# A change to a kernel

A Trainium2 kernel in raw Bass. Each change is traced through the code before it is run; then its result is given, and at the end why.

## The inputs

From the reference program:

~~~python
kernel_name = 'mk_decoder_preln_d1_seqx_r4_e64f81'
~~~

The reference program's inputs, by name, type and shape:

~~~text
x: float32 [8, 256, 512]
ctx_2048: float32 [8, 256, 512]
L0_attn_Wq: float32 [512, 512]
L0_attn_Wk: float32 [512, 128]
L0_attn_Wv: float32 [512, 128]
L0_attn_Wo: float32 [512, 512]
L0_xattn_ssm_kernel: float32 [32, 512]
L0_xattn_D: float32 [32]
L0_ffn_w_gate: float32 [2048, 512]
L0_ffn_w_up: float32 [2048, 512]
L0_ffn_w_down: float32 [512, 2048]
L0_ffn_subln_weight: float32 [2048]
~~~

## The kernel

This version passes the check below. Parts that the changes do not touch are left out, as marked.

~~~python
from contextlib import ExitStack
import concourse.bass as bass
from concourse import mybir
ALU = mybir.AluOpType
ACT = mybir.ActivationFunctionType
AX = mybir.AxisListType
BF16 = mybir.dt.bfloat16
F32 = mybir.dt.float32
F32R = mybir.dt.float32r
I32 = mybir.dt.int32
P = 128
B, T, C = 8, 256, 512
TT = T // P
CK = C // P
HKV, G, DH = 4, 4, 32
HQ = HKV * G
NV = TT * HKV
H2, HD = 32, 8
L = C
LB = L // P
PAIRS = HD * (HD + 1) // 2
WIDE = 64
CW = HD + HD // 2
SHIFTS = 3
EW = CW
KROW = 640
FF = 2048
NT = B * TT
WCH = 12
PIECES = WCH * FF // C
LN_EPS, RMS_EPS, SUB_EPS, Q_EPS = 1e-5, 1.1920929e-07, 1e-6, 1e-5
RSQRT_GUESS = float(0x5F3759DF)
MAGIC = 12582912.0
class Signal:
    def __init__(self, sem, per):
        self.sem, self.per = sem, per
    def at(self, turn, n):
        return turn * self.per + n
def wait(eng, signal, turn, n):
    eng.wait_ge(signal.sem, signal.at(turn, n))
def apart(eng):
    eng.nop(nofuse=True)
def some(n):
    return not isinstance(n, int) or n > 0
def spread(ap, n):
    return ap[:, :, None].broadcast_to([ap.shape[0], ap.shape[1], n])
def attention(nc, ctx, m, x, xt, ctxt, wq, wv, wo, ssm, dskip, wall, krows):
    def sb(name, shape, dt=F32):
        return ctx.enter_context(nc.sbuf_tensor(name, shape, dt))
    def sig(name, per=1):
        return Signal(ctx.enter_context(nc.semaphore(name)), per)
    NH = HKV + HQ
# ... lines 53 to 77 left out
    SB, MB, OB, TB = m.ps[:, 0:2, :], m.ps[:, 2:4, :], m.ps[:, 4:6, :], m.ps[:, 6:8, :]
# ... lines 79 to 101 left out
    def score(n):
        return n // 2 % HKV, n % 2, n // (2 * HKV)
# ... lines 104 to 106 left out
        def next_rows(i):
            wait(sp, s_q, i, 2)
            sp.dma_start(xt_s, xt[bass.ds(i + 1, 1)].rearrange("o p k t -> (o p) k t")).then_inc(d_xt.sem, 16)
        def spread_q(i):
            wait(sp, s_qhi, i, 2)
            wait(sp, s_qlo, i, 2)
            for kv in range(HKV):
                for row in range(4):
                    sp.dma_start(qx[row * DH:(row + 1) * DH, kv, :], qpart[row % 2][kv * DH:(kv + 1) * DH, :]
                                 ).then_inc(d_qx[kv].sem, 16)
# ... lines 117 to 158 left out
    def _(pe):
        def column_sums(bank, w, done):
            for k in range(CK):
                mm = pe.matmul(bank, m.ones[:], w[:, k, :], start=(k == 0), stop=(k == CK - 1))
            mm.then_inc(done.sem, 1)
        def v(i, t, rows=xt_s):
            if t == 0 and rows is xt_s:
# ... lines 166 to 171 left out
            if t == TT - 1:
                mm.then_inc(s_v.sem, 1)
        def q(i, t, k, rows=xt_s):
            mm = pe.matmul(MB[:, t, :], rows[:, k, t * P:(t + 1) * P], wq_s[:, k, :],
                           start=(k == 0), stop=(k == CK - 1))
            if k == CK - 1:
                mm.then_inc(s_q.sem, 1)
        def q_transpose(i, after=True):
            wait(pe, s_klo, i, 1)
            for t in range(TT):
                wait(pe, s_qn, i, t + 1)
                if after and t == 0:
                    wait(pe, s_q2e, i - 2, 1)
                for k in range(CK):
                    mm = pe.transpose(TB[:, t, k * P:(k + 1) * P], qn[:, t, k * P:(k + 1) * P], m.ident[:])
                mm.then_inc(s_qt.sem, 1)
        def k_transpose(i):
            for kv in range(HKV):
                for t in range(TT):
                    mm = pe.transpose(MB[:, kv // 2, (kv % 2 * TT + t) * P:(kv % 2 * TT + t + 1) * P],
                                      kparts[:, t * HKV + kv, :, :, :].rearrange("p a b d -> p (a b d)"), m.ident[:])
                if kv % 2 == 1:
                    mm.then_inc(s_kt.sem, 1)
        def scores(i, n):
            kv, s, gp = score(n)
# ... lines 197 to 204 left out
        def q2_transpose(i, t, has_next=True):
# ... lines 206 to 212 left out
            for k in range(CK):
                mm = pe.transpose(TB[:, t, k * P:(k + 1) * P], xn2[:, t, k * P:(k + 1) * P], m.ident[:])
            mm.then_inc(s_q2t.sem, 1)
        def sum_weights(i, gp, has_prev):
            wait(pe, s_ps, i, HKV * (gp + 1))
            if gp == 0 and has_prev:
                wait(pe, s_x1, i - 1, 2)
            for kv in range(HKV):
                mm = pe.matmul(weight_bank[gp][kv * DH:(kv + 1) * DH, :], m.ones[:, 0:DH], pts[:, (gp * HKV + kv) % 6, :],
                               start=True, stop=True)
            mm.then_inc(s_den.sem, 1)
        def sum_values(i, gp, s, has_prev):
            if s == 0:
# ... lines 226 to 233 left out
            if s == TT - 1:
                mm.then_inc(s_pv.sem, 1)
        def project(i, k):
            wait(pe, s_y, i, max(k, 1))
            for t in range(TT):
                mm = pe.matmul(OB[:, t, :], yt[:, k, t * P:(t + 1) * P], wo_s[:, k, :],
                               start=(k == 0), stop=(k == CK - 1))
                if k == CK - 1:
                    mm.then_inc(s_wo.sem, 1)
        def turn(i, has_prev=True, has_next=True):
            scores(i, 0)
            scores(i, 1)
            for t in range(TT):
                if has_next:
                    v(i + 1, t)
                scores(i, 2 + t)
            for n in range(TT * CK):
                if has_next:
                    q(i + 1, n // CK, n % CK)
                if n == 6:
                    sum_weights(i, 0, has_prev)
                scores(i, 4 + n)
            scores(i, 12)
            sum_values(i, 0, 0, has_prev)
            scores(i, 13)
            sum_values(i, 0, 1, has_prev)
            scores(i, 14)
            if has_prev:
                q2_transpose(i - 1, 0, has_next)
            scores(i, 15)
            for s in range(TT):
                sum_values(i, 1, s, has_prev)
            sum_weights(i, 1, has_prev)
            if has_next:
                q_transpose(i + 1, after=has_prev)
            if not has_prev:
                pe.wait_ge(d_wo.sem, 16)
            for k in range(2):
                project(i, k)
            if has_next:
                k_transpose(i + 1)
            else:
                pe.wait_ge(c_sum.sem, 1)
                pe.matmul(MB[:, 0, 0:3], m.ones[:], wsum[:], start=True, stop=True).then_inc(c_tot.sem, 1)
            if has_prev:
                q2_transpose(i - 1, 1, has_next)
            for k in range(2, CK):
                project(i, k)
# ... lines 282 to 294 left out
        q_transpose(0, after=False)
# ... lines 296 to 311 left out
    def _(act):
        v = TB[:, 0, 0:TT * P]
        def k_square(i):
            wait(act, s_v, i, 1)
            act.activation(sq[:, :, 0:P], v.rearrange("p (t n) -> p t n", t=TT), ACT.Square).then_inc(s_sq.sem, 1)
        def k_high(i):
            act.copy(kparts[:, :, 0, :, :].bitcast(F32R),
                     v.rearrange("p (n d) -> p n d", d=DH)[:, :, None, :].broadcast_to([P, NV, 2, DH])
                     ).then_inc(s_khi.sem, 1)
        def v_copy(i, first=False):
            if not first:
                wait(act, s_vo, i - 1, 1)
            act.copy(vn.rearrange("p t n -> p (t n)"), v).then_inc(s_vn.sem, 1)
        def q_square(i, t):
            wait(act, s_q, i, t + 1)
            act.activation(sq[:, t, P:P + C], MB[:, t, :], ACT.Square).then_inc(s_sq.sem, 1)
        def qk_out(i):
            def q_high(t):
                wait(act, s_qt, i, t + 1)
                act.copy(qpart[0].rearrange("p (g t) -> p g t", g=G)[:, :, t * P:(t + 1) * P].bitcast(F32R),
                         TB[:, t, :].rearrange("p (k t) -> p k t", k=CK)).then_inc(s_qhi.sem, 1)
# ... lines 333 to 338 left out
        def exponential(i, n):
            kv, s, gp = score(n)
            if n == 0:
                wait(act, s_ks, i, 1)
            wait(act, s_sc, i, n + 1)
            c = s * HKV + kv
            act.activation(pt[:, s, kv, gp * C:(gp + 1) * C], SB[:, n % 2, :],
                           ACT.Exp, scale=kscale[:, c:c + 1]).then_inc(s_e.sem, 1)
        def q2_out(i, t):
            wait(act, s_q2t, i, t + 1)
            act.copy(m.qo.rearrange("p l b n -> p l (b n)")[:, :, bass.ds(i * T + t * P, P)],
                     TB[:, t, :].rearrange("p (k t) -> p k t", k=CK)).then_inc(s_q2e.sem, 1)
# ... lines 351 to 359 left out
        def weight_sums(i):
            for r in range(2):
                act.wait_ge(d_ws[r].sem, i * 16)
                act.activation(wst[:, r, :], wst[:, r, :], ACT.Abs,
                               accum_out=m.wabs[:, bass.ds((i - 1) * 2 + r, 1)]).then_inc(s_abs.sem, 1)
        def turn(i, has_prev=True, has_next=True):
            for n in range(3):
                exponential(i, n)
            if has_next:
                if has_prev:
                    wait(act, s_sso, i - 1, 2)
                k_square(i + 1)
            exponential(i, 3)
            if has_next:
                k_high(i + 1)
            exponential(i, 4)
            if has_next:
                v_copy(i + 1)
            for n in range(5, 8):
                exponential(i, n)
            if has_next:
                q_square(i + 1, 0)
            for n in range(8, 11):
                exponential(i, n)
            if has_next:
                q_square(i + 1, 1)
            for n in range(11, 16):
                exponential(i, n)
            if has_prev:
                q2_out(i - 1, 0)
            if has_next:
                qk_out(i + 1)
            if has_prev:
                q2_out(i - 1, 1)
            if has_next and has_prev:
                weight_sums(i)
            project(i, has_prev)
# ... lines 397 to 410 left out
    def _(dve):
        def row(i, t):
            return m.x[:, bass.ds(t * B + i, 1), :].rearrange("p o c -> p (o c)")
        def layer_norm_stats(i, stats, mv, ve, bn, agg, var):
            apart(dve)
            for t in range(TT):
                nc.vector.bn_stats(stats[:, t, :], row(i, t)).then_inc(bn.sem, 1)
            for t in range(TT):
                wait(dve, bn, i, t + 1)
                apart(dve)
                nc.vector.bn_aggr(mv[:, t, :], stats[:, t, :]).then_inc(agg.sem, 1)
            wait(dve, agg, i, 2)
            nc.vector.tensor_scalar(ve[:], mv[:, :, 1], LN_EPS, None, ALU.add).then_inc(var.sem, 1)
        def rows_var(i, first=False):
            if not first:
                wait(dve, s_rs1, i - 1, 1)
            layer_norm_stats(i, stats, mv, ve1, s_bn1, s_mv1, s_ve1)
            nc.vector.tensor_scalar(ev1[:], mv[:, :, 1], LN_EPS, RMS_EPS, ALU.add, ALU.mult).then_inc(s_ev1.sem, 1)
        def centre(w, sums, summed, done):
            dve.wait_ge(summed.sem, 1)
            nc.vector.scalar_tensor_tensor(w, sums, -1.0 / C, w, ALU.mult, ALU.add).then_inc(done.sem, 1)
        def k_low(i):
            wait(dve, s_khi, i, 1)
            wait(dve, s_vn, i, 1)
            nc.vector.tensor_tensor(kparts[:, :, 1, :, :].bitcast(F32R),
                                    TB[:, 0, 0:TT * P].rearrange("p (n d) -> p n d", d=DH)[:, :, None, :]
                                    .broadcast_to([P, NV, 2, DH]),
                                    kparts[:, :, 0, :, :], ALU.subtract).then_inc(s_klo.sem, 1)
        def qk_sums(i, t, after=False):
            wait(dve, s_sq, i, t + 2)
            if after:
                wait(dve, s_q2e, i - 3, 2)
            nc.vector.tensor_reduce(ssq[:, t, :], sq[:, t, :].rearrange("p (n d) -> p n d", d=DH),
                                    AX.X, ALU.add).then_inc(s_ssq.sem, 1)
        def qk_norms(i):
            wait(dve, s_ssq, i, 2)
# ... lines 447 to 455 left out
            for k in range(3):
# ... lines 457 to 460 left out
                wait(dve, s_nr, i, 3 * k + 4)
                nc.vector.scalar_tensor_tensor(rqk[:], nt, 1.5, rqk[:], ALU.add, ALU.mult).then_inc(s_nr.sem, 1)
        def q_normalise(i):
            wait(dve, s_nr, i, 11)
            for t in range(TT):
                nc.vector.tensor_tensor(qn[:, t, :].rearrange("p (h d) -> p h d", d=DH),
                                        MB[:, t, :].rearrange("p (h d) -> p h d", d=DH),
                                        spread(rqk[:, t, HKV:NH], DH), ALU.mult
                                        ).then_inc(s_qn.sem, 1)
        def k_scales(i, first=False):
            if not first:
                wait(dve, s_e, i - 1, 16)
            nc.vector.tensor_scalar(kscale.rearrange("p (t k) -> p t k", t=TT), rqk[:, :, 0:HKV], 1.0, None, ALU.mult).then_inc(s_ks.sem, 1)
        def q_low(i):
            for t in range(TT):
                low, high = (qp.rearrange("p (g t) -> p g t", g=G)[:, :, t * P:(t + 1) * P]
                             for qp in (qpart[1], qpart[0]))
                wait(dve, s_qhi, i, t + 1)
                nc.vector.tensor_tensor(low.bitcast(F32R), TB[:, t, :].rearrange("p (k t) -> p k t", k=CK), high,
                                        ALU.subtract).then_inc(s_qlo.sem, 1)
        y = yt.rearrange("p g t -> p (g t)")
        pieces = ((0, 0, C), (1, 0, C // 2), (1, C // 2, C))
        def invert_sums(i, n):
            gp, a, b = pieces[n]
            wait(dve, s_den, i, gp + 1)
            nc.vector.reciprocal(y[:, gp * C + a:gp * C + b], weight_bank[gp][:, a:b]).then_inc(s_rd.sem, 1)
        def outputs(i, n):
            gp, a, b = pieces[n]
            wait(dve, s_pv, i, gp + 1)
            wait(dve, s_rd, i, n + 1)
            nc.vector.tensor_tensor(y[:, gp * C + a:gp * C + b], value_bank[gp][:, a:b], y[:, gp * C + a:gp * C + b],
                                    ALU.mult).then_inc(s_y.sem, 1)
        def residual(i):
            wait(dve, s_sso, i, 2)
            nc.vector.tensor_scalar(ve3[:], sso[:], 1.0 / C, RMS_EPS, ALU.mult, ALU.add).then_inc(s_ve3.sem, 1)
            wait(dve, s_ro, i, 1)
            for t in range(TT):
                nc.vector.scalar_tensor_tensor(row(i, t), OB[:, t, :], ro[:, t:t + 1], row(i, t),
                                               ALU.mult, ALU.add).then_inc(s_x1.sem, 1)
            wait(dve, s_x1, i, 2)
            layer_norm_stats(i, stats2, mv2, ve4, s_bn2, s_mv2, s_ve4)
        def residual_norm(i):
            wait(dve, s_rs4, i, 1)
            for t in range(TT):
                nc.vector.tensor_scalar(xn2[:, t, :], row(i, t), mv2[:, t, 0:1], rs4[:, t:t + 1],
                                        ALU.subtract, ALU.mult).then_inc(s_xn2.sem, 1)
        def weight_sums():
            dve.wait_ge(s_abs.sem, WCH)
            nc.vector.tensor_reduce(wsum[:], m.wabs.rearrange("p (w k) -> p w k", w=3), AX.X, ALU.add
                                    ).then_inc(c_sum.sem, 1)
        def weight_means():
            dve.wait_ge(c_tot.sem, 1)
            nc.vector.tensor_scalar(m.wmean[:], MB[:, 0, 0:3], 1.0 / (FF * C), Q_EPS, ALU.mult, ALU.max
                                    ).then_inc(c_mean.sem, 1)
            dve.wait_ge(c_mean.sem, 1)
            nc.vector.reciprocal(wrec[:], m.wmean[:]).then_inc(c_scale.sem, 1)
            dve.wait_ge(c_scale.sem, 1)
            nc.vector.tensor_copy(m.wscale.rearrange("p (w k) -> p w k", w=3), spread(wrec[:], PIECES // 3))
        def turn(i, has_prev=True, has_next=True, more=True, older=True):
            if has_prev:
                residual(i - 1)
            if has_next:
                k_low(i + 1)
            if has_prev:
                residual_norm(i - 1)
            if has_next:
                qk_sums(i + 1, 0, after=older)
                invert_sums(i, 0)
                qk_sums(i + 1, 1)
                qk_norms(i + 1)
                q_normalise(i + 1)
            else:
                weight_sums()
                invert_sums(i, 0)
            outputs(i, 0)
            if has_next:
                q_low(i + 1)
            for n in (1, 2):
                invert_sums(i, n)
                outputs(i, n)
            if has_next:
                k_scales(i + 1)
            else:
                weight_means()
            if more:
                rows_var(i + 2)
        nc.vector.memset(half[:], -0.5).then_inc(c_half.sem, 1)
        nc.vector.memset(m.ones[:], 1.0).then_inc(c_ones.sem, 1)
        nc.vector.memset(m.magic[:, 0:1], MAGIC).then_inc(c_ones.sem, 1)
        nc.vector.memset(m.magic[:, 1:2], -MAGIC).then_inc(c_ones.sem, 1)
        nc.vector.memset(kp[:, 0:P - 1], 0.0).then_inc(c_pad.sem, 1)
        nc.vector.memset(kp[:, P - 1 + L:KROW], 0.0).then_inc(c_pad.sem, 1)
# ... lines 553 to 568 left out
        dve.wait_ge(d_k.sem, 32)
        nc.vector.tensor_tensor(kp[:, P - 1:P], kp[:, P - 1:P], dk[:], ALU.add).then_inc(c_kp.sem, 1)
        dve.wait_ge(d_x.sem, TT * 16)
        turn(0, has_prev=False, older=False)
# ... lines 573 to 580 left out
    def _(pool):
        def power(out, var, signal_in, signal_out, i):
            wait(pool, signal_in, i, 1)
            nc.gpsimd.tensor_tensor(out[:], var[:], half[:], ALU.pow).then_inc(signal_out.sem, 1)
        def values(i, first=False):
            wait(pool, s_vn, i, 1)
            if not first:
                wait(pool, s_pv, i - 1, 2)
            wait(pool, s_rs1, i, 1)
            apart(pool)
            nc.gpsimd.tensor_tensor(vo[:], vn[:], spread(rs1[:], P), ALU.mult).then_inc(s_vo.sem, 1)
        def add_weights(i, n, has_prev):
            gp, kv = n // HKV, n % HKV
            wait(pool, s_e, i, 2 * (n + 1))
            if n == 6:
                wait(pool, s_den, i, 1)
            elif n == 0 and has_prev:
                wait(pool, s_den, i - 1, 2)
            nc.gpsimd.tensor_tensor(pts[:, n % 6, :], pt[:, 0, kv, gp * C:(gp + 1) * C],
                                    pt[:, 1, kv, gp * C:(gp + 1) * C], ALU.add).then_inc(s_ps.sem, 1)
        def turn(i, has_prev=True, has_next=True):
            if has_prev:
                power(ro, ve3, s_ve3, s_ro, i - 1)
            add_weights(i, 0, has_prev)
            if has_prev:
                power(rs4, ve4, s_ve4, s_rs4, i - 1)
            for n in range(1, 2 * HKV):
                add_weights(i, n, has_prev)
            if has_next:
                power(rs1, ve1, s_ve1, s_rs1, i + 1)
                values(i + 1)
        nc.gpsimd.memset(m.ident[:], 0.0).then_inc(c_ident.sem, 1)
        pool.wait_ge(c_ident.sem, 1)
        nc.gpsimd.affine_select(out=m.ident[:], in_=m.ident[:], compare_op=ALU.not_equal, fill=1.0, base=0,
# ... lines 615 to 629 left out
def load_toeplitz(eng, m, krows, h, r):
    eng.dma_start(m.toep[r][:], bass.AP(krows.tensor, h * KROW, [[1, P], [1, L]])).then_inc(m.d_toep[r].sem, 16)
def load_context(eng, m, ctxt, h, r):
    eng.dma_start(m.ctx[r].rearrange("p n d -> p (n d)"), ctxt[bass.ds(h, 1)].rearrange("o p n -> (o p) n")
                  ).then_inc(m.d_ctx[r].sem, 16)
def window(t, at, *dims):
    return bass.AP(t.tensor, t.offset + at, [t.ap[0], *[list(d) for d in dims]])
def context_products(nc, m, r, first):
    c, kv = m.ctx[r][:], m.kv[r].rearrange("p l (b s) -> p (l b) s", s=PAIRS)
    n = HD // 2 - first
    whole = nc.gpsimd.tensor_tensor(window(kv, first, (PAIRS, LB * B), (1, n), (HD // 2, HD)),
                                    window(c, 0, (CW, LB * B), (0, n), (1, HD)),
                                    window(c, first, (CW, LB * B), (1, n), (1, HD)), ALU.mult)
    if first == 0:
        whole.then_inc(m.s_sq.sem, 1)
    return nc.gpsimd.tensor_tensor(kv[:, :, HD * HD // 2:PAIRS], c[:, :, 0:HD // 2], c[:, :, HD // 2:HD], ALU.mult)
def convolutions(pe, m, r):
    for lb in range(LB):
        for d in range(lb + 1):
            mm = pe.matmul(m.ps[:, LB * r + lb, :].rearrange("p (b s) -> p b s", s=WIDE)[:, :, 0:PAIRS],
                           m.toep[r][:, d * P:(d + 1) * P],
                           m.kv[r][:, lb - d, :].rearrange("p (b s) -> p b s", s=PAIRS),
                           start=(d == 0), stop=(d == lb))
    return mm
def convolve(nc, ctx, m, ctxt, wall, krows):
    def sb(name, shape, dt=F32):
        return ctx.enter_context(nc.sbuf_tensor(name, shape, dt))
    def sig(name, per=1):
        return Signal(ctx.enter_context(nc.semaphore(name)), per)
    NB = LB * B
# ... lines 660 to 670 left out
    PR, H = H2 // 2, HD // 2
    def sums(r):
        return m.ps[:, LB * r:LB * (r + 1), :].rearrange("p l (b s) -> p (l b) s", s=WIDE)
# ... lines 674 to 683 left out
    def add_up(dve, h, r):
        dve.wait_ge(s_z1.sem, h + 1)
        dve.wait_ge(s_z2.sem, h + 1)
        apart(dve)
        nc.vector.tensor_reduce(qo[:, :, bass.ds(h * HD, HD)], z[r][:], AX.X, ALU.add).then_inc(s_red.sem, 1)
    def sync(sp):
        def toeplitz(i, r):
            sp.wait_ge(m.s_conv.sem, 2 * i + r - 1)
            load_toeplitz(sp, m, krows, 2 * i + r, r)
        def context(i, r):
            sp.wait_ge(m.s_kv.sem, 2 * i + r - 1)
            sp.wait_ge(s_sq.sem, 2 * i + r - 1)
            load_context(sp, m, ctxt, 2 * i + r, r)
        def weights(i, s, first=False):
            if not first:
                sp.wait_ge(s_tern.sem, 3 * i + s - 2)
            sp.dma_start(wst[:, s, :], wall[bass.ds(3 * i + s, 1)].rearrange("o p n -> (o p) n")
                         ).then_inc(d_wc[s].sem, 16)
        for s in range(3):
            weights(0, s, first=True)
        with sp.Fori(1, PR - 1) as i:
            toeplitz(i, 0)
            context(i + 1, 0)
            toeplitz(i, 1)
            weights(i, 0)
            weights(i, 1)
            context(i + 1, 1)
            weights(i, 2)
        for r in range(2):
            toeplitz(PR - 1, r)
        for s in range(3):
            weights(PR - 1, s)
    def gpsimd(pool):
        def multiply_shifted(h, r, first=False):
            pool.wait_ge(s_ys.sem, h + 1)
            pool.wait_ge(s_qd.sem, h + 1)
            if not first:
                pool.wait_ge(s_red.sem, h - 1)
            nc.gpsimd.tensor_tensor(z[r][:, :, :, HD - SHIFTS:HD].rearrange("p n j s -> p n s j"),
                                    window(ys[r][:], SHIFTS - 1, (SHIFTS * EW, NB), (EW - 1, SHIFTS), (1, HD)),
                                    window(qd[r][:], HD - 1, (2 * HD, NB), (-1, SHIFTS), (1, HD)), ALU.mult
                                    ).then_inc(s_z2.sem, 1)
        def turn(i, r, first=False):
            h = 2 * i + r
            pool.wait_ge(m.s_conv.sem, h - 1)
            pool.wait_ge(m.d_ctx[r].sem, 16 * (i + 1))
            context_products(nc, m, r, 1).then_inc(m.s_kv.sem, 1)
            multiply_shifted(h - 2, r, first)
        for r in range(2):
            turn(1, r, first=True)
        with pool.Fori(2, PR) as i:
            for r in range(2):
                turn(i, r)
        for r in range(2):
            multiply_shifted(H2 - 2 + r, r)
    def tensor(pe):
        def conv(h, r, heads_loaded):
            pe.wait_ge(m.d_toep[r].sem, heads_loaded * 16)
            pe.wait_ge(m.s_kv.sem, h + 1)
            pe.wait_ge(s_sq.sem, h + 1)
            convolutions(pe, m, r).then_inc(m.s_conv.sem, 1)
        conv(1, 1, 1)
        with pe.Fori(1, PR) as i:
            for r in range(2):
                pe.wait_ge(s_z1.sem, 2 * i + r - 1)
                conv(2 * i + r, r, i + 1)
    def scalar(act):
        def empty(h, r, first=False):
            act.wait_ge(m.s_conv.sem, h + 1)
            if not first:
                act.wait_ge(s_z2.sem, h - 1)
            y = sums(r)[:, :, 0:H * HD].rearrange("p n (i d) -> p n d i", d=H)[:, :, 1:H, :]
            act.copy(ys[r][:, :, :, SHIFTS:SHIFTS + HD], y)
            act.copy(ys[r][:, :, :, 0:SHIFTS], y[:, :, :, HD - SHIFTS:HD]).then_inc(s_ys.sem, 1)
        def squares(h, r, loads):
            act.wait_ge(m.d_ctx[r].sem, loads * 16)
            act.activation(window(m.kv[r].rearrange("p l n -> p (l n)"), 0, (PAIRS, NB), (H, HD)),
                           m.ctx[r][:, :, 0:HD], ACT.Square).then_inc(s_sq.sem, 1)
        def double(h, r, first=False):
            if not first:
                act.wait_ge(s_z1.sem, h - 1)
                act.wait_ge(s_z2.sem, h - 1)
            act.copy(qd[r][:], qo[:, :, bass.ds(h * HD, HD)][:, :, None, :].broadcast_to([P, NB, 2, HD])
                     ).then_inc(s_qd.sem, 1)
        def ternary(i, s):
            n = 3 * i + s
            act.wait_ge(d_wc[s].sem, (i + 1) * 16)
            apart(act)
            act.activation(wst[:, s, :], wst[:, s, :], ACT.Identity, bias=m.magic[:, 0:1],
                           scale=m.wscale[:, bass.ds(n, 1)]).then_inc(s_rnd.sem, 1)
            act.wait_ge(s_rnd.sem, n + 1)
            apart(act)
            act.activation(wt[:, bass.ds(n, 1), :].rearrange("p o n -> p (o n)"),
                           wst[:, s, :], ACT.Sign, bias=m.magic[:, 1:2]).then_inc(s_tern.sem, 1)
        def turn(i, first=False):
            for r in range(2):
                empty(2 * i + r, r, first)
                squares(2 * i + r + 2, r, i + 2)
                ternary(i, 2 * r)
                double(2 * i + r + 2, r)
                if r == 0:
                    ternary(i, 1)
        for r in range(2):
            double(r, r, first=True)
        turn(0, first=True)
        with act.Fori(1, PR - 1) as i:
            turn(i)
        for r in range(2):
            empty(H2 - 2 + r, r)
        for s in range(3):
            ternary(PR - 1, s)
    def vector(dve):
        multiply(dve, 0, 0)
        multiply(dve, 1, 1)
        add_up(dve, 0, 0)
        with dve.Fori(1, PR - 1) as i:
            for r in range(2):
                dve.wait_ge(s_red.sem, 2 * i + r - 1)
                multiply(dve, 2 * i + r, r)
                add_up(dve, 2 * i + r - 1, 1 - r)
    return sync, tensor, scalar, vector, gpsimd, multiply, add_up
def ffn(nc, ctx, m, g, out, multiply, add_up):
    def sb(name, shape, dt=F32):
        return ctx.enter_context(nc.sbuf_tensor(name, shape, dt))
    def two(name, shape, dt=F32):
        return [sb(f"{name}{r}", shape, dt) for r in range(2)]
    def sig(name, per=1):
        return Signal(ctx.enter_context(nc.semaphore("f_" + name)), per)
    IC = FF // C
    FK = FF // P
    gate_w, up_w = m.wt[:, 0:4, :], m.wt[:, 4:8, :]
    down_w = m.wt[:, 8:12, :].rearrange("p a (b n) -> p (a b) n", n=C)
# ... lines 816 to 819 left out
    identb = sb("identb", [P, P], BF16)
# ... lines 821 to 830 left out
    act_w = [m.big[:, 0:FF], m.big[:, FF:2 * FF]]
    act32 = m.big[:, 2 * FF:3 * FF]
    act8 = [y.bitcast(BF16)[:, 0:FF] for y in ys]
    act8t = two("act8t", [P, FK, P], BF16)
    mb4 = sb("mb4", [P, IC])
    cc, sm, var, r4, cr, mb, bm, rb, qs = (sb(n, [P, 1]) for n in (
        "cc", "sm", "var", "r4", "cr", "mb", "bm", "rb", "qs"))
    fd = two("fd", [P, 1])
    ot = two("ot", [P, C])
    GB, UB, TB, DB = m.ps[:, 0:2, :], m.ps[:, 2:4, :], m.ps[:, 4, :], m.ps[:, 7, :]
    xn = m.ps[:, 5, :]
    tbb = TB.bitcast(BF16)
    first_banks, first_rows = [GB[:, 0, :], GB[:, 1, :]], UB[:, 0, :].bitcast(BF16)
    d_g, c_ident, c_half, c_w3 = (sig(n) for n in ("g_in", "ident", "half", "w3"))
    s_turned, s_x2, s_bn, s_mv, s_ve, s_rs, s_xn = (sig(n) for n in (
        "turned", "x2", "bn", "mv", "ve", "rs", "xn"))
    s_mx, s_cl, s_rc, s_s127, s_cx, s_cx2, s_cf = (sig(n) for n in ("mx", "cl", "rc", "s127", "cx", "cx2", "cf"))
    s_x32, s_xq, s_xqt, s_xqe = (sig(n) for n in ("x32", "xq", "xqt", "xqe"))
    s_g, s_u, s_rl, s_r2, s_a, s_as, s_w, s_mb4 = (sig(n, IC) for n in ("g", "u", "rl", "r2", "a", "as", "w", "mb4"))
    s_sm, s_cc, s_var, s_r4, s_mb, s_cr, s_bm, s_rb, s_qs, s_fd = (sig(n) for n in (
        "sm", "cc", "var", "r4", "mb", "cr", "bm", "rb", "qs", "fd"))
    s_a32, s_a8, s_dn, s_fin = (sig(n) for n in ("a32", "a8", "dn", "fin"))
    d_a8t, d_xqt = ([sig(f"d_{n}{r}") for r in range(2)] for n in ("a8t", "xqt"))
    d_place = sig("d_place", 16)
    d_o = [sig("d_o0"), sig("d_o1")]
    outv = out.rearrange("b (t p) c -> (b t) p c", p=P)
    def schedule(turn, fori):
        turn(0, 0, after=False, last=False)
        turn(1, 1, last=False)
        turn(2, 0, pair=1, final_first=False)
        turn(3, 1, pair=1)
        turn(4, 0, pair=2)
        turn(5, 1, pair=2, stores=1)
        with fori(3, NT // 2 - 1) as i:
            for r in range(2):
                turn(2 * i + r, r, pair=i, stores=i - 2 + r)
        turn(NT - 2, 0, pair=NT // 2 - 1, stores=NT // 2 - 3, rows=False)
        turn(NT - 1, 1, pair=NT // 2 - 1, stores=NT // 2 - 2, rows=False, more=False)
    def sync(sp):
        def place(t, half=0):
            sp.dma_start(conv_part[:], qo[:, :, bass.ds(t * T - half * (B * T - P), P)]).then_inc(d_place.sem, 16)
        def place_next(t, half=0):
            wait(sp, s_turned, t - 1, 1)
            place(t, half)
        def store(t, r, half=0):
            wait(sp, s_fin, t, 1)
            sp.dma_start(outv[bass.ds(t * TT - half * (NT - 1), 1)].rearrange("o p c -> (o p) c"), ot[r][:]
                         ).then_inc(d_o[r].sem, 16)
        def turn_act(t, r):
            wait(sp, s_a8, t, 1)
            apart(sp)
            sp.dma_start(act8t[r][:], act8[r], transpose=True).then_inc(d_a8t[r].sem, 16)
        def turn_rows(t, r, first=False):
            if not first:
                wait(sp, s_u, t - 2, IC)
                apart(sp)
            wait(sp, s_xq, t, 1)
            apart(sp)
            sp.dma_start(xqt[r][:], xq[r][:], transpose=True).then_inc(d_xqt[r].sem, 16)
        sp.wait_ge(m.s_red.sem, H2 // 2)
        place(2)
        sp.wait_ge(m.s_tern.sem, PIECES)
        sp.dma_start(gb[:], g.rearrange("(o n) -> o n", o=1).broadcast_to([P, FF])).then_inc(d_g.sem, 16)
        place_next(3)
        turn_rows(1, 1, first=True)
# ... lines 896 to 906 left out
        place_next(B, 1)
        turn_act(3, 1)
        turn_rows(6, 0)
        store(2, 0)
        with sp.Fori(3, 5) as i:
            for r in range(2):
                place_next(2 * i + r + 3, 1)
                turn_act(2 * i + r - 2, r)
                turn_rows(2 * i + r + 1, 1 - r)
                store(2 * i + r - 3, 1 - r)
        place_next(13, 1)
        turn_act(8, 0)
        turn_rows(11, 1)
        store(7, 1)
        for t in range(11, NT - 1):
            if t + 3 < NT:
                place_next(t + 3, 1)
            turn_act(t - 2, t % 2)
            turn_rows(t + 1, (t + 1) % 2)
            store(t - 3, (t + 1) % 2, 1)
        for t in range(NT - 3, NT):
            turn_act(t, t % 2)
            store(t - 1, (t - 1) % 2, 1)
        store(NT - 1, 1, 1)
        for r in range(2):
            sp.wait_ge(d_o[r].sem, 16 * NT // 2)
    def tensor(pe):
        def turn_conv_part(t, part=conv_part, bank=TB):
            if part is conv_part:
                wait(pe, d_place, t - 2, 16)
                wait(pe, s_x2, t - 1, 1)
            for k in range(LB):
                mm = pe.transpose(bank[:, k * P:(k + 1) * P], part[:, k, :], m.ident[:])
            mm.then_inc(s_turned.sem, 1)
        def turn_first_rows():
            wait(pe, s_xq, 0, 1)
            for k in range(CK):
                mm = pe.transpose(first_rows[:, k * P:(k + 1) * P], xq[0][:, k * P:(k + 1) * P], identb[:])
            mm.then_inc(s_xqt.sem, 1)
        def down(t, r, turned, first=False):
            pe.wait_ge(d_a8t[r].sem, turned * 16)
            if first:
                pe.wait_ge(m.s_tern.sem, PIECES)
            else:
                wait(pe, s_fin, t - 1, 1)
            for k in range(FK):
                mm = pe.matmul(DB, act8t[r][:, k, :], down_w[:, k, :], start=(k == 0), stop=(k == FK - 1))
            mm.then_inc(s_dn.sem, 1)
        def turn(t, r, after=True, last=True, rows=True, more=True, pair=0, stores=0, final_first=True):
            if after:
                pe.wait_ge(d_xqt[r].sem, (pair + r) * 16)
            else:
                wait(pe, s_xqe, t, 1)
            for n in range(IC):
                if n >= 2:
                    wait(pe, s_a, t, n - 1)
                elif after:
                    wait(pe, s_a, t - 1, n + 3)
                for bank, wt, s in ((GB, gate_w, s_g), (UB, up_w, s_u)):
                    for k in range(CK):
                        mm = pe.matmul(bank[:, n % 2, :], xqt[r][:, k, :], wt[:, k, n * C:(n + 1) * C],
                                       start=(k == 0), stop=(k == CK - 1))
                    mm.then_inc(s.sem, 1)
                if n == 0 and rows:
                    turn_conv_part(t + 2)
            if last:
                down(t - 2, r, pair, first=not final_first)
        pe.wait_ge(m.s_red.sem, H2 // 2)
        pe.wait_ge(m.s_z1.sem, H2 - 1)
        for t in range(2):
            turn_conv_part(t, qo[:, :, t * T:t * T + P], first_banks[t])
        pe.wait_ge(c_ident.sem, 2)
        turn_first_rows()
        pe.wait_ge(m.s_tern.sem, PIECES * 2 // 3)
        schedule(turn, pe.Fori)
        for t in (NT - 2, NT - 1):
            down(t, t % 2, NT // 2)
    def scalar(act):
        def relu(t, n):
            wait(act, s_g, t, n + 1)
            act.activation(rl[n % 2][:], GB[:, n % 2, :], ACT.Relu).then_inc(s_rl.sem, 1)
            wait(act, s_rl, t, n + 1)
            act.activation(r2[n % 2][:], rl[n % 2][:], ACT.Square).then_inc(s_r2.sem, 1)
        def square(t, n, after=True):
            wait(act, s_a, t, n + 1)
            if n >= 1:
                wait(act, s_as, t, n)
            elif after:
                wait(act, s_as, t - 1, IC)
                wait(act, s_sm, t - 1, 1)
            act.activation(asq[:], a[n % 2][:], ACT.Square, accum_out=ss[:, n:n + 1]).then_inc(s_as.sem, 1)
        def first_rows_out():
            wait(act, s_xqt, 0, 1)
            act.copy(xqt[0].rearrange("p k t -> p (k t)"), first_rows[:, 0:C]).then_inc(s_xqe.sem, 1)
        def rows_scaled(t):
            wait(act, s_s127, t, 1)
            wait(act, s_xq, t - 1, 1)
            act.activation(xq32, xn, ACT.Identity, bias=m.magic[:, 0:1], scale=s127[:]).then_inc(s_x32.sem, 1)
        def quantise(t, r):
            wait(act, s_qs, t, 1)
            act.activation(act32, act_w[r], ACT.Identity, bias=m.magic[:, 0:1], scale=qs[:]).then_inc(s_a32.sem, 1)
        def turn(t, r, after=True, last=True, rows=True, more=True, pair=0, stores=0, final_first=True):
            relu(t, 0)
            if after:
                square(t - 1, 3)
            relu(t, 1)
            if more:
                rows_scaled(t + 1)
            relu(t, 2)
            square(t, 0, after)
            square(t, 1)
            relu(t, 3)
            if after:
                quantise(t - 1, 1 - r)
            square(t, 2)
        first_rows_out()
        schedule(turn, act.Fori)
        square(NT - 1, 3)
        quantise(NT - 1, 1)
    def vector(dve):
        def row(t):
            return m.x[:, bass.ds(t, 1), :].rearrange("p o c -> p (o c)")
        def rows_x2(t, bank=TB):
            wait(dve, s_turned, t, 1)
            nc.vector.tensor_tensor(row(t), bank, row(t), ALU.add).then_inc(s_x2.sem, 1)
        def rows_stats(t):
            wait(dve, s_x2, t, 1)
            apart(dve)
            nc.vector.bn_stats(st[:], row(t)).then_inc(s_bn.sem, 1)
        def rows_mean(t):
            wait(dve, s_bn, t, 1)
            apart(dve)
            nc.vector.bn_aggr(mv[:], st[:]).then_inc(s_mv.sem, 1)
        def rows_var(t):
            wait(dve, s_mv, t, 1)
            nc.vector.tensor_scalar(ve[:], mv[:, 1:2], LN_EPS, None, ALU.add).then_inc(s_ve.sem, 1)
        def rows_norm(t, first=False):
            wait(dve, s_rs, t, 1)
            if not first:
                wait(dve, s_x32, t - 1, 1)
            nc.vector.tensor_scalar(xn, row(t), mv[:, 0:1], rs[:], ALU.subtract, ALU.mult).then_inc(s_xn.sem, 1)
        def rows_greatest(t):
            wait(dve, s_xn, t, 1)
            nc.vector.tensor_reduce(mx[:], xn, AX.X, ALU.max, apply_absolute_value=True).then_inc(s_mx.sem, 1)
# ... lines 1051 to 1062 left out
        def first_rows_int():
            wait(dve, s_s127, 0, 1)
            nc.vector.tensor_scalar(xq32, xn, s127[:], MAGIC, ALU.mult, ALU.add).then_inc(s_x32.sem, 1)
            wait(dve, s_x32, 0, 1)
            nc.vector.tensor_scalar(xq[0][:], xq32, -MAGIC, None, ALU.add).then_inc(s_xq.sem, 1)
        def chunk(t, n, after=True):
            wait(dve, s_r2, t, n + 1)
            wait(dve, s_u, t, n + 1)
            if n >= 2 or after:
                tp, np_ = (t, n - 1) if n >= 2 else (t - 1, n - 1 + IC)
                wait(dve, s_as, tp, np_)
                wait(dve, s_w, tp, np_)
            nc.vector.tensor_tensor(a[n % 2][:], UB[:, n % 2, :], r2[n % 2][:], ALU.mult).then_inc(s_a.sem, 1)
        def greatest(t, n, r):
            wait(dve, s_w, t, n + 1)
            nc.vector.tensor_reduce(mb4[:, n:n + 1], act_w[r][:, n * C:(n + 1) * C], AX.X, ALU.max,
                                    apply_absolute_value=True).then_inc(s_mb4.sem, 1)
        def scale(t, r):
            cf = cf_all[:, bass.ds(t, 1)]
            wait(dve, s_as, t, IC)
            nc.vector.tensor_reduce(sm[:], ss[:], AX.X, ALU.add).then_inc(s_sm.sem, 1)
            nc.vector.tensor_scalar(cc[:], cf, cf, 1.0 / FF, ALU.mult, ALU.mult).then_inc(s_cc.sem, 1)
            wait(dve, s_cc, t, 1)
            wait(dve, s_sm, t, 1)
            nc.vector.tensor_scalar(var[:], sm[:], cc[:], SUB_EPS, ALU.mult, ALU.add).then_inc(s_var.sem, 1)
            wait(dve, s_mb4, t, IC)
            nc.vector.tensor_reduce(mb[:], mb4[:], AX.X, ALU.max).then_inc(s_mb.sem, 1)
        def scale_b(t, r):
            cf = cf_all[:, bass.ds(t, 1)]
            wait(dve, s_r4, t, 1)
            nc.vector.tensor_scalar(cr[:], r4[:], cf, None, ALU.mult).then_inc(s_cr.sem, 1)
            wait(dve, s_mb, t, 1)
            wait(dve, s_cr, t, 1)
            nc.vector.tensor_scalar(bm[:], mb[:], cr[:], Q_EPS, ALU.mult, ALU.max).then_inc(s_bm.sem, 1)
            wait(dve, s_bm, t, 1)
            nc.vector.reciprocal(rb[:], bm[:]).then_inc(s_rb.sem, 1)
            wait(dve, s_rb, t, 1)
            nc.vector.tensor_scalar(qs[:], rb[:], cr[:], 127.0, ALU.mult, ALU.mult).then_inc(s_qs.sem, 1)
            nc.vector.tensor_scalar(fd[r][:], bm[:], m.wmean[:, 2:3], 1.0 / 127.0, ALU.mult, ALU.mult
                                    ).then_inc(s_fd.sem, 1)
        def final(t, r, stores):
            wait(dve, s_dn, t, 1)
            wait(dve, s_fd, t, 1)
            if some(stores):
                dve.wait_ge(d_o[r].sem, stores * 16)
            nc.vector.scalar_tensor_tensor(ot[r][:], DB, fd[r][:], row(t), ALU.mult, ALU.add).then_inc(s_fin.sem, 1)
        def turn(t, r, after=True, last=True, rows=True, more=True, pair=0, stores=0, final_first=True):
            chunk(t, 0, after)
            if last and final_first:
                final(t - 3, 1 - r, stores)
            if not after:
                rows_norm(t + 1)
                rows_greatest(t + 1)
                rows_scale(t + 1)
            if rows:
                rows_x2(t + 2)
            if after:
                greatest(t - 1, 3, 1 - r)
            if rows:
                rows_stats(t + 2)
            chunk(t, 1, after)
            if after:
                scale(t - 1, 1 - r)
            if rows:
                rows_mean(t + 2)
                rows_var(t + 2)
            if after:
                wait(dve, s_mb, t - 1, 1)
            greatest(t, 0, r)
            if after:
                scale_b(t - 1, 1 - r)
            chunk(t, 2)
            greatest(t, 1, r)
            if rows:
                rows_norm(t + 2)
            chunk(t, 3)
            if rows:
                rows_greatest(t + 2)
                rows_scale(t + 2)
            greatest(t, 2, r)
# ... lines 1143 to 1156 left out
        add_up(dve, even, 0)
        rows_norm(0, first=True)
        rows_greatest(0)
        rows_scale(0)
        first_rows_int()
        rows_x2(1, first_banks[1])
        rows_stats(1)
        add_up(dve, odd, 1)
        rows_mean(1)
        rows_var(1)
        schedule(turn, dve.Fori)
        greatest(NT - 1, 3, 1)
        scale(NT - 1, 1)
        final(NT - 3, 1, NT // 2 - 2)
        scale_b(NT - 1, 1)
        for t in (NT - 2, NT - 1):
            final(t, t % 2, NT // 2 - 1)
    def gpsimd(pool):
        def power(out, var, ready, done, t):
            wait(pool, ready, t, 1)
            nc.gpsimd.tensor_tensor(out[:], var[:], half[:], ALU.pow).then_inc(done.sem, 1)
        def weigh(t, n, r):
            wait(pool, s_a, t, n + 1)
            nc.gpsimd.tensor_tensor(act_w[r][:, n * C:(n + 1) * C], a[n % 2][:], gb[:, n * C:(n + 1) * C], ALU.mult
                                    ).then_inc(s_w.sem, 1)
        def integers(t, r, after=True):
            wait(pool, s_a32, t, 1)
            if after:
                wait(pool, s_dn, t - 2, 1)
            apart(pool)
            nc.gpsimd.tensor_scalar(act8[r][:], act32, 1.0, -MAGIC, ALU.mult, ALU.add).then_inc(s_a8.sem, 1)
        def rows_integers(t, r, stored):
            wait(pool, s_x32, t, 1)
            if some(stored):
                pool.wait_ge(d_xqt[r].sem, stored * 16)
            apart(pool)
            nc.gpsimd.tensor_scalar(xq[r][:], xq32, 1.0, -MAGIC, ALU.mult, ALU.add).then_inc(s_xq.sem, 1)
        def turn(t, r, after=True, last=True, rows=True, more=True, pair=0, stores=0, final_first=True):
            weigh(t, 0, r)
            weigh(t, 1, r)
            if after:
                power(r4, var, s_var, s_r4, t - 1)
            if more:
                rows_integers(t + 1, 1 - r, pair)
            if rows:
                power(rs, ve, s_ve, s_rs, t + 2)
            weigh(t, 2, r)
            weigh(t, 3, r)
            if after:
                integers(t - 1, 1 - r, after=last and final_first)
        nc.gpsimd.memset(identb[:], 0.0).then_inc(c_ident.sem, 1)
        pool.wait_ge(c_ident.sem, 1)
        nc.gpsimd.affine_select(out=identb[:], in_=identb[:], compare_op=ALU.not_equal, fill=1.0, base=0,
                                pattern=[[-1, P]], channel_multiplier=1).then_inc(c_ident.sem, 1)
        pool.wait_ge(c_half.sem, 1)
        power(rs, ve, s_ve, s_rs, 0)
        power(rs, ve, s_ve, s_rs, 1)
        pool.wait_ge(d_g.sem, 16)
        schedule(turn, pool.Fori)
        power(r4, var, s_var, s_r4, NT - 1)
        integers(NT - 1, 1)
    return sync, tensor, scalar, vector, gpsimd
class Memory:
    pass
def decoder_layer(nc, x, xt, ctxt, wq, wv, wo, ssm, dskip, wall, g, out):
    krows = nc.dram_tensor("krows", (H2, KROW), F32, kind="Internal").ap()
    with ExitStack() as ctx:
        def sb(name, shape, dt=F32):
            return ctx.enter_context(nc.sbuf_tensor(name, shape, dt))
        m = Memory()
        m.x = sb("x_all", [P, NT, C])
        m.qo = sb("qo", [P, LB, B, T])
        m.big = sb("big", [P, 8192])[:]
        m.ident, m.ones = sb("ident", [P, P]), sb("ones", [P, P])
        m.magic = sb("magic", [P, 2])
        m.wabs, m.wscale, m.wmean = sb("wabs", [P, WCH]), sb("wscale", [P, PIECES]), sb("wmean", [P, 3])
        m.ps = ctx.enter_context(nc.psum_tensor("ps", [P, 8, 512], F32))
# ... lines 1234 to 1236 left out
        m.d_ctx = [Signal(ctx.enter_context(nc.semaphore(f"d_ctx{r}")), 16) for r in range(2)]
        m.d_toep = [Signal(ctx.enter_context(nc.semaphore(f"d_toep{r}")), 16) for r in range(2)]
        m.s_kv, m.s_sq, m.s_conv = (Signal(ctx.enter_context(nc.semaphore(n)), 1) for n in ("s_kv", "s_csq", "s_conv"))
        with ExitStack() as stage:
            m.wst = stage.enter_context(nc.sbuf_tensor("wst", [P, 2, FF], F32))
# ... lines 1242 to 1249 left out
        def _(sp):
            conv_sync(sp)
            ffn_sync(sp)
        @block.tensor
        def _(pe):
            conv_tensor(pe)
            ffn_tensor(pe)
        @block.scalar
        def _(act):
            conv_scalar(act)
            ffn_scalar(act)
        @block.vector
        def _(dve):
            conv_vector(dve)
            ffn_vector(dve)
        @block.gpsimd
        def _(pool):
            conv_gpsimd(pool)
            ffn_gpsimd(pool)
def kernel(**inputs):
# ... lines 1270 to 1288 left out
    aps = [nc.dram_tensor(f"in_{k}", v.shape, mybir.dt.from_np(v.dtype), kind="ExternalInput").ap()
           for k, v in arrays.items()]
    out = nc.dram_tensor("out_y", (B, T, C), F32, kind="ExternalOutput").ap()
# ... lines 1292 to 1295 left out
~~~

## The check

Each version is built for the chip and then run in the instruction-level simulator with its race detector on. The run must end, and the outputs must be finite and agree with the reference within bounds. A version can fail by a data race, a semaphore race, a deadlock, NaN or inf, wrong values, a read of memory that it has not written, or a refusal by the build. The simulator fills memory that was never written with NaN and refuses most reads of bytes that still belong to an earlier tile. The race detector takes semaphore waits and drains, with what follows from them, as order. Queue order serves between TensorE's matmuls and transposes, except in the row-tile case below; on another engine it does not order a compute instruction's write after an earlier compute instruction's read, whatever the distance. It also counts as data races, when nothing orders them, two engines on one PSUM bank and 32-partition quadrant, reads included; two matmuls from different row tiles of one tiling mode into one bank and quadrant; and two Pool instructions in which different Q7 cores both read or both write the same 16 partitions, the cores being counted from each operand's start partition. A wait on an engine's compute instruction covers its earlier compute instructions. Most reads of SBUF or PSUM bytes last written under another tensor's name are refused, padding included.

## Change 1, to the kernel above

~~~diff
--- before.py
+++ after.py
@@ -852,6 +852,9 @@
     s_a32, s_a8, s_dn, s_fin = (sig(n) for n in ("a32", "a8", "dn", "fin"))
     d_a8t, d_xqt = ([sig(f"d_{n}{r}") for r in range(2)] for n in ("a8t", "xqt"))
     d_place = sig("d_place", 16)
+    s_half, s_turned14, s_out14, s_scaled15, s_int_act, s_int_pool, s_turned15, s_even15, s_odd15 = (
+        sig(n) for n in ("half14", "turned14", "out14", "scaled15", "int_act", "int_pool", "turned15", "even15",
+                         "odd15"))
     d_o = [sig("d_o0"), sig("d_o1")]
     outv = out.rearrange("b (t p) c -> (b t) p c", p=P)
     def schedule(turn, fori):
@@ -866,6 +869,11 @@
                 turn(2 * i + r, r, pair=i, stores=i - 2 + r)
         turn(NT - 2, 0, pair=NT // 2 - 1, stores=NT // 2 - 3, rows=False)
         turn(NT - 1, 1, pair=NT // 2 - 1, stores=NT // 2 - 2, rows=False, more=False)
+    turned_a, turned_b = m.ps[:, 4, :].bitcast(BF16), m.ps[:, 6, :].bitcast(BF16)
+    turned_14 = [turned_a, turned_b]
+    turned_15 = [m.ps[:, b, :].bitcast(BF16)[:, 0:C] for b in (5, 3, 2, 1)]
+    last_bank = m.ps[:, 0, :]
+    HF = FF // 2
     def sync(sp):
         def place(t, half=0):
             sp.dma_start(conv_part[:], qo[:, :, bass.ds(t * T - half * (B * T - P), P)]).then_inc(d_place.sem, 16)
@@ -924,10 +932,9 @@
             turn_act(t - 2, t % 2)
             turn_rows(t + 1, (t + 1) % 2)
             store(t - 3, (t + 1) % 2, 1)
-        for t in range(NT - 3, NT):
-            turn_act(t, t % 2)
-            store(t - 1, (t - 1) % 2, 1)
-        store(NT - 1, 1, 1)
+        turn_act(NT - 3, 1)
+        for t in range(NT - 4, NT):
+            store(t, t % 2, 1)
         for r in range(2):
             sp.wait_ge(d_o[r].sem, 16 * NT // 2)
     def tensor(pe):
@@ -979,8 +986,34 @@
         turn_first_rows()
         pe.wait_ge(m.s_tern.sem, PIECES * 2 // 3)
         schedule(turn, pe.Fori)
-        for t in (NT - 2, NT - 1):
-            down(t, t % 2, NT // 2)
+        for h in range(2):
+            pe.wait_ge(s_half.sem, h + 1)
+            for k in range(FK // 2):
+                mm = pe.transpose(turned_14[h][:, k * P:(k + 1) * P], act8[0][:, h * HF + k * P:h * HF + (k + 1) * P],
+                                  identb[:])
+            mm.then_inc(s_turned14.sem, 1)
+        def last_turned(n):
+            pe.wait_ge(s_int_act.sem if n % 2 == 0 else s_int_pool.sem, n // 2 + 1)
+            for k in range(CK):
+                mm = pe.transpose(turned_15[n][:, k * P:(k + 1) * P], act8[1][:, n * C + k * P:n * C + (k + 1) * P],
+                                  identb[:])
+            mm.then_inc(s_turned15.sem, 1)
+        def last_down(bank, acts, n, done, count):
+            pe.wait_ge(done.sem, count)
+            for k in range(n * CK, (n + 1) * CK):
+                mm = pe.matmul(bank, acts[:, k, :], down_w[:, k, :], start=(k == 0), stop=(k == FK - 1))
+            return mm
+        wait(pe, s_fin, NT - 3, 1)
+        for n in range(3):
+            last_down(DB, act8t[0], n, s_out14, n // 2 + 1)
+        last_turned(0)
+        last_turned(1)
+        last_down(DB, act8t[0], 3, s_out14, 2).then_inc(s_dn.sem, 1)
+        last_turned(2)
+        last_turned(3)
+        for n in range(IC):
+            mm = last_down(last_bank, act8t[1], n, s_even15 if n % 2 == 0 else s_odd15, n // 2 + 1)
+        mm.then_inc(s_dn.sem, 1)
     def scalar(act):
         def relu(t, n):
             wait(act, s_g, t, n + 1)
@@ -1022,7 +1055,18 @@
         first_rows_out()
         schedule(turn, act.Fori)
         square(NT - 1, 3)
-        quantise(NT - 1, 1)
+        for h in range(2):
+            act.wait_ge(s_turned14.sem, h + 1)
+            act.copy(act8t[0][:, h * FK // 2:(h + 1) * FK // 2, :].rearrange("p k t -> p (k t)"), turned_14[h]
+                     ).then_inc(s_out14.sem, 1)
+        for n in (0, 2):
+            act.wait_ge(s_scaled15.sem, n + 1)
+            act.activation(act8[1][:, n * C:(n + 1) * C], act32[:, n * C:(n + 1) * C], ACT.Identity,
+                           bias=m.magic[:, 1:2]).then_inc(s_int_act.sem, 1)
+        for n in (1, 3):
+            act.wait_ge(s_turned15.sem, n + 1)
+            act.copy(act8t[1][:, n * CK:(n + 1) * CK, :].rearrange("p k t -> p (k t)"), turned_15[n]
+                     ).then_inc(s_odd15.sem, 1)
     def vector(dve):
         def row(t):
             return m.x[:, bass.ds(t, 1), :].rearrange("p o c -> p (o c)")
@@ -1100,12 +1144,12 @@
             nc.vector.tensor_scalar(qs[:], rb[:], cr[:], 127.0, ALU.mult, ALU.mult).then_inc(s_qs.sem, 1)
             nc.vector.tensor_scalar(fd[r][:], bm[:], m.wmean[:, 2:3], 1.0 / 127.0, ALU.mult, ALU.mult
                                     ).then_inc(s_fd.sem, 1)
-        def final(t, r, stores):
+        def final(t, r, stores, bank=DB):
             wait(dve, s_dn, t, 1)
             wait(dve, s_fd, t, 1)
             if some(stores):
                 dve.wait_ge(d_o[r].sem, stores * 16)
-            nc.vector.scalar_tensor_tensor(ot[r][:], DB, fd[r][:], row(t), ALU.mult, ALU.add).then_inc(s_fin.sem, 1)
+            nc.vector.scalar_tensor_tensor(ot[r][:], bank, fd[r][:], row(t), ALU.mult, ALU.add).then_inc(s_fin.sem, 1)
         def turn(t, r, after=True, last=True, rows=True, more=True, pair=0, stores=0, final_first=True):
             chunk(t, 0, after)
             if last and final_first:
@@ -1169,8 +1213,17 @@
         scale(NT - 1, 1)
         final(NT - 3, 1, NT // 2 - 2)
         scale_b(NT - 1, 1)
-        for t in (NT - 2, NT - 1):
-            final(t, t % 2, NT // 2 - 1)
+        dve.wait_ge(s_half.sem, 2)
+        dve.wait_ge(s_qs.sem, NT)
+        for n in range(IC):
+            nc.vector.tensor_scalar(act32[:, n * C:(n + 1) * C], act_w[1][:, n * C:(n + 1) * C], qs[:], MAGIC,
+                                    ALU.mult, ALU.add).then_inc(s_scaled15.sem, 1)
+        for n in (0, 2):
+            dve.wait_ge(s_turned15.sem, n + 1)
+            nc.vector.tensor_copy(act8t[1][:, n * CK:(n + 1) * CK, :].rearrange("p k t -> p (k t)"), turned_15[n]
+                                  ).then_inc(s_even15.sem, 1)
+        final(NT - 2, 0, NT // 2 - 1)
+        final(NT - 1, 1, NT // 2 - 1, last_bank)
     def gpsimd(pool):
         def power(out, var, ready, done, t):
             wait(pool, ready, t, 1)
@@ -1202,7 +1255,7 @@
                 power(rs, ve, s_ve, s_rs, t + 2)
             weigh(t, 2, r)
             weigh(t, 3, r)
-            if after:
+            if after and more:
                 integers(t - 1, 1 - r, after=last and final_first)
         nc.gpsimd.memset(identb[:], 0.0).then_inc(c_ident.sem, 1)
         pool.wait_ge(c_ident.sem, 1)
@@ -1213,8 +1266,17 @@
         power(rs, ve, s_ve, s_rs, 1)
         pool.wait_ge(d_g.sem, 16)
         schedule(turn, pool.Fori)
+        def integers_of(r, a, b, done):
+            nc.gpsimd.tensor_scalar(act8[r][:, a:b], act32[:, a:b], 1.0, -MAGIC, ALU.mult, ALU.add
+                                    ).then_inc(done.sem, 1)
+        wait(pool, s_a32, NT - 2, 1)
+        wait(pool, s_dn, NT - 4, 1)
+        integers_of(0, 0, HF, s_half)
         power(r4, var, s_var, s_r4, NT - 1)
-        integers(NT - 1, 1)
+        integers_of(0, HF, FF, s_half)
+        for n in (1, 3):
+            pool.wait_ge(s_scaled15.sem, n + 1)
+            integers_of(1, n * C, (n + 1) * C, s_int_pool)
     return sync, tensor, scalar, vector, gpsimd
 class Memory:
     pass
~~~

### Trace

1. Hunks in order (NT = 16, IC = 4, FK = 16, CK = 4, HF = 1024).
- Nine new semaphores, `s_half` to `s_odd15`.
- PSUM views: `turned_14` on banks 4 and 6 as bf16 [128,1024], `turned_15` on banks 5, 3, 2, 1 as bf16 [128,512], `last_bank` on bank 0.
- sync: `turn_act` for tiles 14 and 15 goes, with its waits on `s_a8`; stores 12 to 15 stay.
- tensor: `down(14)`, `down(15)` go, with waits on `d_a8t`, `s_fin`; PE transposes of `act8` and split matmul groups come.
- scalar: `quantise(15, 1)` goes; copies into `act8t`, activations into `act8[1]`.
- `final` takes `bank`.
- vector: `act32` for tile 15, copies into `act8t[1]`, finals 14 and 15.
- gpsimd `turn`: `integers` is skipped when `more` is false (tile 14, in turn 15).
- gpsimd tail: `integers_of` for `act8[0]` halves and chunks 1, 3 of `act8[1]`.

2. Counts. `integers` now runs for tiles 0 to 13, so `s_a8` ends at 14; `turn_act(13, 1)` waits for 14. `s_a32` ends at 15 (tile 14, in turn 15) and Pool waits `s_a32, NT - 2, 1` = 15. `s_dn` is 14 after turn 15 (`down(13)`), then 15 and 16 from the tail, matching finals 14 and 15. `s_qs` reaches 16 in `scale_b(15)`. `final(13, 1, 6)` waits `d_o[1]` 96 (stores 1 to 11), finals 14 and 15 wait 112 (stores to 12, to 13). Each new semaphore has one incrementing engine. All targets are reachable.

3. Cycle? Pool half 0 needs `s_a32` 15 and `s_dn` 13, both from the schedule. `power(r4, ..., 15)` needs `s_var` 16 from `scale(15)`, which needs ACT `square(15, 3)`, placed before ACT's new waits. Half 1 follows; DVE passes `s_half` 2 after `scale_b(15)`. PE: transposes 14, `s_fin` 14 from `final(13)`, `s_out14`, then `s_int_act` 1. ACT: copies 14, then `s_scaled15` 1 and 3, which DVE raises before waiting on `s_turned15`. ACT's odd copies come after both `s_int_act` increments. No cycle forms.

4. Operands. bf16 transposes write bf16 in aligned runs of 128; `identb` is bf16, written in the Pool preamble and waited by `pe.wait_ge(c_ident.sem, 2)`. A bank holds 1024 bf16, so `k * P` up to 1024 fits. `h * FK // 2` gives 0:8 and 8:16. Pool touches only SBUF. DVE and ACT write bf16 to SBUF, not PSUM. `qs[:]` is an fp32 [128,1] pointer scalar. PSUM has no new space.

5. Bank 4 (TB) and bank 6. The last reader of TB is `rows_x2(15)` in DVE turn 13. PE turn 14, n = 2, waits `s_a` of tile 14, a later DVE instruction, which covers it. Bank 6 has no printed user in `ffn`; the convolution's reads in banks 4 to 7 precede through `pe.wait_ge(m.s_z1.sem, H2 - 1)` and the later `s_a` waits. ACT reads each half after `s_turned14` h + 1, and PE's second half goes to the other bank. Ordered.

6. Banks 5, 3, 2, 1, 0. Bank 5 (`xn`): last read by ACT `rows_scaled(15)` in turn 14 and DVE turn 13; `last_turned(0)` waits `s_int_act` 1, a later ACT instruction. Bank 3 is read by `chunk(15, 3)`, bank 2 by `chunk(15, 2)`; `wait(pe, s_fin, NT - 3, 1)` names `final(13)`, issued after them on DVE. Banks 1 and 0 are read by `relu(15, 3)`, `relu(15, 2)`, covered by `s_out14`. Readers: DVE takes banks 5 and 2, ACT 3 and 1, each after `s_turned15` n + 1, never two engines on one bank. DB is rewritten after `s_fin` 14; tile 15 goes to bank 0 while `final(14)` reads DB. Both groups open with `start=(k == 0)`, and the interleaved transposes clear bits only in their own banks, per the Trainium skill's PSUM page.

7. `act8[0]`. Pool writes it after `s_dn` 13, i.e. `down(12)`, which waited `d_a8t[0]` for the DMA that read `act8[0]`. It reads `act32` after `s_a32` 15. PE reads after `s_half`. Closed.

8. `act32`. DVE overwrites it for tile 15 after `dve.wait_ge(s_half.sem, 2)`, which covers both Pool reads of tile 14 and, through `s_a32`, ACT's write. `act_w[1]` was written by `weigh(15, n)`, waited in `greatest(15, 3, 1)`. `qs` is waited by `s_qs` 16. ACT and Pool read chunk n after `s_scaled15` n + 1.

9. `qs` overwritten by `scale_b(15)` while `quantise(14)` reads it? `scale(15)` waits `s_as` of tile 15 at IC, `square(15, 3)`, issued after `quantise(14)` on ACT. Covered.

10. `act8[1]`. The old `integers(15, 1)` waited `s_dn` 14. Is the new write ordered after the DMA `turn_act(13, 1)` that reads `act8[1]`? Chain: that DMA raises `d_a8t[1]` to 112 (tiles 1, 3, ..., 13), `down(13, 1, 7)` waits 7·16 = 112, `final(13)` waits `s_dn` 14, DVE's later `s_scaled15` increments cover it, and both ACT and Pool wait on `s_scaled15`. The race detector follows such chains. ACT and Pool write disjoint columns.

11. `act8t`. `act8t[0]` was last read by `down(12)`; ACT's copy waits `s_turned14`, a later PE instruction. `act8t[1]` was last read by `down(13)`; copies wait `s_turned15`. Earlier DMA writes are covered through the same `down` waits. PE reads `act8t[0]` k 0 to 7 after `s_out14` 1, k 8 to 15 after 2; `act8t[1]` chunk n after `s_even15` or `s_odd15` at n // 2 + 1. All sixteen k slices are written.

12. Layout. The PE transpose puts column k·128 + p at partition p of slice k. Whether the DMA transpose gave the same order the Trainium skill does not say; the printed `turn_first_rows` and `first_rows_out` build `xqt[0]` this way for matmuls that otherwise take DMA-transposed `xqt`, and `down_w[:, k, :]` is indexed by the same k. Values: x·qs + MAGIC rounds in fp32 on DVE with possibly two roundings instead of a fused one, moving only rare ties by one step; subtracting MAGIC gives integers to 127, exact in bf16.

13. Neighbours. Pool instructions all start at partition 0, so cores match. DVE's copies and finals touch different tiles; `ot[0]`, `ot[1]` wait `d_o` 112. `fd[0]` for tile 14 is not rewritten; `fd[1]` for tile 15 is rewritten by `scale_b(15)` after `final(13)` read it: `scale_b` waits `s_bm` and `s_rb`, later DVE instructions that cover `final(13)`. The end wait `d_o` 128 holds. The shapes of `ys` behind `act8` and part of `sync` are left out.

14. No certain fault appears. The riskiest new access is the write to `act8[1]` without the old `s_dn` wait, closed by `final(NT - 3, 1, ...)` ahead of the `s_scaled15` increments; next, bank 3 reuse, closed by `wait(pe, s_fin, NT - 3, 1)`. The version should pass; a residual race or a shortage of semaphores in the unseen total is the remaining risk.

Verdict before the run: it passes the check (chance of passing: 82 in 100).

### Result

The version passed the check. It also gave the right result on a Trainium2 chip.

## Why change 1 passed

A near version failed with a data race:

~~~text
PsumBankConflict: PSUM bank conflict (core 0): DVE READ(ps) and the earlier PE WRITE(ps) both use PSUM bank 5, partitions 0-31, and nothing orders them: the earlier instruction is PE instruction #1877 and engine DVE is only synchronized with PE instructions through #1873.
Prior Instruction I-2993 :  PE Matmult out=[dt.bfloat16@ps_set+6016:[[8192, 128], [1, 128]]] in=[dt.bfloat16@identb_set:[[128, 128], [1, 128]], dt.bfloat16@ys1_set+896:[[2304, 128], [1, 128]]] start_tensor_calc=True stop_tensor_calc=True is_transpose=True tile_size=(128, 128) tile_position=(0, 0)  update:S[f_turned15]++1
[cut]
~~~

From that version to this one:

~~~diff
--- before.py
+++ after.py
@@ -872,6 +872,5 @@
     turned_a, turned_b = m.ps[:, 4, :].bitcast(BF16), m.ps[:, 6, :].bitcast(BF16)
     turned_14 = [turned_a, turned_b]
-    turned_c, turned_d = m.ps[:, 5, :].bitcast(BF16), m.ps[:, 3, :].bitcast(BF16)
-    turned_15 = [turned_c[:, 0:C], turned_c[:, C:2 * C], turned_d[:, 0:C], turned_d[:, C:2 * C]]
+    turned_15 = [m.ps[:, b, :].bitcast(BF16)[:, 0:C] for b in (5, 3, 2, 1)]
     last_bank = m.ps[:, 0, :]
     HF = FF // 2
@@ -1274,6 +1273,6 @@
         wait(pool, s_dn, NT - 4, 1)
         integers_of(0, 0, HF, s_half)
+        power(r4, var, s_var, s_r4, NT - 1)
         integers_of(0, HF, FF, s_half)
-        power(r4, var, s_var, s_r4, NT - 1)
         for n in (1, 3):
             pool.wait_ge(s_scaled15.sem, n + 1)
~~~

It holds because each chunk of `turned_15` has its own PSUM bank: `for b in (5, 3, 2, 1)`. DVE reads chunks 0 and 2 (banks 5, 2), ACT chunks 1 and 3 (banks 3, 1), each after `s_turned15` reaches n + 1. That wait covers only the transposes up to chunk n, and PE does not wait for the copies, so PE's next chunk must land in another bank.

The deciding rule comes from the message, and the Trainium skill's "PSUM — Partial Sum Buffer" agrees: two engines on one bank and quadrant collide even on disjoint columns.

The near version put chunks 0 and 1 in `turned_c[:, 0:C]` and `turned_c[:, C:2 * C]`, both bank 5. The prior instruction is the last transpose of `last_turned(1)`: source `ys1_set+896` = 512 + 3·128, output `ps_set+6016` = 5·1024 + 896, raising `f_turned15`. The DVE read is likely the copy of `turned_15[0]` after `s_turned15` ≥ 1: DVE is synchronized through #1873, the write is #1877, a gap of CK = 4 transposes. By the code, ACT's read of chunk 1 would also meet DVE in bank 5, and bank 3 repeats the pattern (not run).

The added banks are free in time: `wait(pe, s_fin, NT - 3, 1)` covers `chunk(15, 2)` on bank 2, and the `s_out14` waits cover `relu(15, 3)` on bank 1.

The trace in hindsight. Step 6 decided it: it gave each `turned_15` chunk its bank and reader and found no bank shared, which is where the near version broke. Step 14 ranked the `act8[1]` write as riskiest and left the bank split unnamed.

Step 5 rested on the left-out `multiply` for the convolution's last reads of bank 6, step 12 inferred the DMA transpose order from `first_rows_out`, and step 13 noted the unseen shape of `ys`. The check's pass settles the semaphore total and the race doubt for the detector; the right result on the chip bears out the layout and rounding of step 12 for these inputs.

To carry over. When PE transposes are pipelined chunk by chunk into PSUM while DVE or ACT copy out earlier chunks, list the bank of every chunk and check that a reader's wait covers every PE write and every other engine's access to that bank and quadrant that does not itself wait for the reader, not only the columns it reads.
